# A change to a kernel

A Trainium2 kernel in raw Bass. Each change is traced through the code before it is run; then its result is given, and at the end why.

## The inputs

From the reference program:

~~~python
kernel_name = 'mk_flamingo_gated_d1_seqx_r4_baa6c3'
~~~

The reference program's inputs, by name, type and shape:

~~~text
x: float32 [64, 128, 256]
ctx_1024: float32 [64, 128, 256]
mask_BxS2_bf0: bool [64, 128]
g_xattn: float32 [1]
g_ffn: float32 [1]
L0_xattn_Wq: float32 [256, 1024]
L0_xattn_Wk: float32 [256, 1024]
L0_xattn_Wv: float32 [256, 1024]
L0_xattn_Wo: float32 [1024, 256]
L0_xattn_bo: float32 [256]
L0_ffn_w_gate: float32 [768, 256]
L0_ffn_w_up: float32 [768, 256]
L0_ffn_w_down: float32 [256, 768]
~~~

## The kernel

This version passes the check below. Parts that the changes do not touch are left out, as marked.

~~~python
from contextlib import ExitStack
import concourse.bass as bass
from concourse import mybir
ALU = mybir.AluOpType
ACT = mybir.ActivationFunctionType
F32 = mybir.dt.float32
F32R = mybir.dt.float32r
I16 = mybir.dt.int16
U16 = mybir.dt.uint16
U8 = mybir.dt.uint8
X = mybir.AxisListType.X
ABSMAX = bass.bass_isa.ReduceOp.absmax
P = 128
NB = 4
HD = 64
SCALE = HD ** -0.5
# ... lines 17 to 22 left out
def split(hi, lo):
    return [(hi, hi), (lo, hi), (hi, lo)]
def wait(eng, s, n):
    if not isinstance(n, int) or n > 0:
        eng.wait_ge(s, n)
def attention(nc, x, ctx, mask, g_xattn, wq, wk, wv, wo, bo, w_ffn, ident, x1_d, xn2_d, w_raw, amax_x):
    B, S, D = x.shape
# ... lines 30 to 35 left out
    T = NB * P
    VH = 512
    assert NC == 8 and INNER == 2 * VH
    YC = 3
    jobs = []
    for c in range(NC):
        jobs += [(c, "q", 0)]
        if c == NC - 1:
            jobs += [(c, "t", n) for n in range(KC)]
        jobs += [(c, "k", 0)]
        if c < 2:
            jobs += [(c, "v", 2 * c), (c, "v", 2 * c + 1)]
        elif c < 6:
            jobs += [(c, "v", NB + c - 2)]
        if c == YC:
            jobs += [(c, "y", 0), (c, "y", 1)]
    jobs += [(NC - 1, "t", n) for n in range(KC, 2 * KC)]
    NJ = len(jobs)
    FIRST = 2 * KC
    y_at = jobs.index((YC, "y", 0))
    last_k = jobs.index((NC - 1, "k", 0))
    assert NJ % 2 == 0 and FIRST % 2 == 0 and y_at % 2 == 0
    def first_job(n):
        return NJ - FIRST + n
    def jobs_of(c, kind):
        return [(i, n) for i, (cc, k, n) in enumerate(jobs) if cc == c and k == kind]
    def nth(g, i):
        if isinstance(g, int) and g == G:
            return i % 2, NJ // 2 * G - 1
        skipped = 0 if isinstance(g, int) and (g < 0 or (g == 0 and i < y_at)) else 1
        if isinstance(g, int) and g == G - 1 and i == last_k:
            skipped += KC // 2
        return i % 2, (FIRST + i) // 2 + (NJ // 2) * g - skipped
    with ExitStack() as st:
        def sb(name, shape, dt=F32):
            return st.enter_context(nc.sbuf_tensor(name, shape, dt))
        def sem(name):
            return st.enter_context(nc.semaphore(name))
        w_hi = [sb(f"w{n}_hi", [P, KC * INNER], F32R) for n in "qkvo"]
        w_lo = [sb(f"w{n}_lo", [P, KC * INNER], F32R) for n in "qkvo"]
        x_in = sb("x_in", [P, NB, D])
        ctx_in = sb("ctx_in", [P, NB, D])
        xn = sb("xn", [P, NB, D])
# ... lines 79 to 86 stand in the diff
        probT = sb("probT", [P, 2, NB, P])
        neg_max = sb("neg_max", [P, 2, NB])
        psums = sb("psums", [P, 2, NB])
        rsums = sb("rsums", [P, 2, NB])
        o_hi = sb("o_hi", [P, T], F32R)
        o_lo = sb("o_lo", [P, T], F32R)
        yT_sb = sb("yT_sb", [P, KC, T])
        mask_u8 = sb("mask_u8", [P, NB, P], U8)
        mask_add = sb("mask_add", [P, NB, P])
        causal = sb("causal", [P, P])
        x1 = sb("x1", [P, NB, D])
        xn2 = sb("xn2", [P, NB, D])
        bo_g = sb("bo_g", [P, D])
        tg = sb("tg", [P, 1])
        stats = sb("stats", [P, NB, 6])
        mean = sb("mean", [P, NB])
        stats2 = sb("stats2", [P, NB, 6])
        mean2 = sb("mean2", [P, NB])
        vare = sb("vare", [P, NB])
        vare2 = sb("vare2", [P, NB])
        m_sum, m_dif, v_sum, m_sq, v_eps = (sb(n, [P, NB]) for n in ("m_sum", "m_dif", "v_sum", "m_sq", "v_eps"))
        rstd = sb("rstd", [P, NB])
        rstd2 = sb("rstd2", [P, NB])
        mhalf = sb("mhalf", [P, NB])
        proj = [st.enter_context(nc.psum_tensor(f"proj{b}", [P, T], F32)) for b in range(2)]
        score = [st.enter_context(nc.psum_tensor(f"score{h}", [P, NB, P], F32)) for h in range(2)]
        trans = st.enter_context(nc.psum_tensor("trans", [P, NB, P], F32))
        pv = st.enter_context(nc.psum_tensor("pv", [P, NB, P], F32))
        yT = [st.enter_context(nc.psum_tensor(f"yT{n}", [P, T], F32)) for n in range(KC)]
        w_loaded = [sem(f"w{n}_loaded") for n in "qkvo"]
        w_high = sem("w_high")
        w_ready = sem("w_ready")
        small_loaded = sem("small_loaded")
        x_loaded = sem("x_loaded")
        ctx_loaded = sem("ctx_loaded")
        mask_loaded = sem("mask_loaded")
        ident_zero = sem("ident_zero")
        consts = sem("consts")
        gate_ready = sem("gate_ready")
        bo_ready = sem("bo_ready")
        stats_done = sem("stats_done")
        var_ready = sem("var_ready")
        rstd_ready = sem("rstd_ready")
        xn_ready = sem("xn_ready")
        xres_ready = sem("xres_ready")
        mask_ready = sem("mask_ready")
# ... lines 133 to 138 stand in the diff
        exp_done = sem("exp_done")
        recip_done = sem("recip_done")
        normed = sem("normed")
        transposed = sem("transposed")
        probT_copied = [sem(f"probT_copied{h}") for h in range(2)]
        pv_done = sem("pv_done")
        out_high = sem("out_high")
        out_split = sem("out_split")
        yT_copied = sem("yT_copied")
        wo_done = sem("wo_done")
        stats2_done = sem("stats2_done")
        var2_ready = sem("var2_ready")
        rstd2_ready = sem("rstd2_ready")
        xn2_ready = sem("xn2_ready")
        x1_stored = sem("x1_stored")
        xn2_stored = sem("xn2_stored")
        W1 = w_raw.shape[1] // 3
        NBLK = W1 // WBLOCK
        w_int = sb("w_int", [P, W1], I16)
        w_max = sb("w_max", [P, NBLK])
        w_scale = sb("w_scale", [P, NBLK])
        w_inv = sb("w_inv", [P, NBLK])
        ffn_loaded = sem("ffn_loaded")
        dequantised = sem("dequantised")
        def wait_x1(eng, g):
            if isinstance(g, int) and g == 0:
                return
            for i, n in jobs_of(YC, "y"):
                b, before = nth(g, i)
                eng.wait_ge(copied[b], before + 1)
        def drive(eng, step):
            for c in range(NC):
                step(0, c)
            with eng.Fori(1, G - 1) as i:
                for c in range(NC):
                    step(i, c)
            for c in range(NC):
# ... lines 176 to 187 left out
        def _(sp):
# ... lines 189 to 192 left out
            def load_mask(g):
                rows = mask[bass.ds(g * NB, NB)].rearrange("(o b) k -> o b k", o=1)
                sp.dma_start(mask_u8[:], rows.broadcast_to([P, NB, P])).then_inc(mask_loaded, 16)
# ... lines 196 to 214 left out
            def load_next(g):
                sp.wait_ge(mask_ready, g + 1)
                sp.wait_ge(projected[1], nth(g, 1)[1])
# ... lines 218 to 224 left out
            for n, w in enumerate(w_ffn):
# ... lines 226 to 235 left out
        def _(gp):
# ... lines 237 to 251 left out
            def step(g, c):
                u, new, soft, old, more = parts(g, c)
                if soft:
                    for h in range(2):
                        gp.wait_ge(recip_done, 2 * (u - 1) + h + 1)
                        pr = prob[:, (c + 1) % 2, h]
                        gp.tensor_tensor(pr, pr, rsums[:, h, :].rearrange("p (b o) -> p b o", o=1).broadcast_to([P, NB, P]),
                                         ALU.mult).then_inc(normed, 1)
                if c == YC and new:
                    gp.wait_ge(x_loaded, 16 * (g + 1))
                    wait_x1(gp, g)
                    gp.tensor_tensor(xres[:], x_in[:], bo_g[:].rearrange("p (o n) -> p o n", o=1).broadcast_to([P, NB, D]),
                                     ALU.add).then_inc(xres_ready, 1)
                if c == YC + 1 and new and not (isinstance(g, int) and g == 0):
                    make_rstd2(g - 1)
                if c == 5 and new and more:
                    make_rstd(g + 1)
            make_rstd(0)
            gp.wait_ge(gate_ready, 1)
            gp.tensor_scalar(bo_g[:], bo_g[:], tg[:, 0:1], None, ALU.mult).then_inc(bo_ready, 1)
            gp.wait_ge(bo_ready, 1)
            drive(gp, step)
            make_rstd2(G - 1)
        @block.scalar
        def _(act):
            def w_high_part(n):
                act.wait_ge(w_loaded[n], 16)
                nc.scalar.activation(w_hi[n][:], w_stage(n), ACT.Copy).then_inc(w_high, 1)
            def high(g, i, n):
                b, before = nth(g, i)
                act.wait_ge(projected[b], before + 1)
                nc.scalar.activation(t_hi[n // KC][:, n % KC, :], proj[b][:], ACT.Copy).then_inc(high_done, 1)
            def exps(u, c, h):
                wait(act, transposed, 2 * (u - 2) + h + 1)
                act.wait_ge(max_done, 2 * u + h + 1)
                wait(act, normed, 2 * (u - 1) + h + 1)
                for b in range(NB):
                    nc.scalar.activation(prob[:, c % 2, h, b, :], masked[:, h, b, :], ACT.Exp,
                                         bias=neg_max[:, h, b:b + 1],
                                         accum_out=psums[:, h, b:b + 1]).then_inc(exp_done, 1)
            def step(g, c):
                u, new, soft, old, more = parts(g, c)
                if new:
                    (i, _), = jobs_of(c, "q")
# ... lines 296 to 302 stand in the diff
                    for i, n in ts[:KC]:
                        high(g, i, n)
                if old:
                    act.wait_ge(transposed, 2 * (u - 2) + 1)
                    wait(act, pv_done, u - 2)
                    nc.scalar.activation(probT[:, 0], trans[:], ACT.Copy).then_inc(probT_copied[0], 1)
                if c == 2 and not (isinstance(g, int) and g == 0):
                    copy_y(g - 1)
                if soft:
                    exps(u - 1, c + 1, 0)
                if new:
                    (i, _), = jobs_of(c, "k")
# ... lines 315 to 321 stand in the diff
                    exps(u - 1, c + 1, 1)
                if nxt:
                    high(g, *ts[KC + 1])
                if old:
                    act.wait_ge(pv_done, u - 1)
                    wait(act, wo_done, u - 2)
                    nc.scalar.activation(o_hi[:], pv[:], ACT.Copy).then_inc(out_high, 1)
            def copy_y(g):
                act.wait_ge(wo_done, NC * (g + 1))
                wait_x1(act, g)
                for k in range(KC):
                    nc.scalar.activation(yT_sb[:, k, :], yT[k][:], ACT.Copy).then_inc(yT_copied, 1)
            w_high_part(0)
            w_high_part(1)
            for n in range(2 * KC):
                high(-1, first_job(n), n)
            w_high_part(2)
            act.wait_ge(small_loaded, 32)
            nc.scalar.activation(tg[:], tg[:], ACT.Tanh).then_inc(gate_ready, 1)
            w_high_part(3)
            drive(act, step)
        @block.vector
        def _(dve):
            def w_low_part(n):
                dve.wait_ge(w_high, n + 1)
                nc.vector.tensor_tensor(w_lo[n][:], w_stage(n), w_hi[n][:].bitcast(F32), ALU.subtract).then_inc(w_ready, 1)
            MOMENTS = NB + 6
            def moments(stats, mean, var_eps, done, n, ready):
                v = nc.vector
                dve.wait_ge(done, n)
                v.tensor_tensor(m_sum[:], stats[:, :, 1], stats[:, :, 4], ALU.add).then_inc(done, 1)
                v.tensor_tensor(m_dif[:], stats[:, :, 1], stats[:, :, 4], ALU.subtract).then_inc(done, 1)
                v.tensor_tensor(v_sum[:], stats[:, :, 2], stats[:, :, 5], ALU.add).then_inc(done, 1)
                dve.wait_ge(done, n + 3)
                v.tensor_scalar(mean[:], m_sum[:], 0.5, None, ALU.mult).then_inc(done, 1)
                v.tensor_tensor(m_sq[:], m_dif[:], m_dif[:], ALU.mult).then_inc(done, 1)
                v.tensor_scalar(v_eps[:], v_sum[:], 1.0 / D, EPS, ALU.mult, ALU.add).then_inc(done, 1)
                dve.wait_ge(done, n + 6)
                v.scalar_tensor_tensor(var_eps[:], m_sq[:], 0.25, v_eps[:], ALU.mult, ALU.add).then_inc(ready, 1)
            def layernorm_stats(g):
                dve.wait_ge(x_loaded, 16 * (g + 1))
                for b in range(NB):
                    nc.vector.bn_stats(stats[:, b, :], x_in[:, b, :]).then_inc(stats_done, 1)
            def layernorm_moments(g):
                moments(stats, mean, vare, stats_done, MOMENTS * g + NB, var_ready)
            def normalise(g):
                dve.wait_ge(rstd_ready, g + 1)
                for b in range(NB):
                    last = nc.vector.tensor_scalar(xn[:, b, :], x_in[:, b, :], mean[:, b:b + 1], rstd[:, b:b + 1],
                                                   ALU.subtract, ALU.mult)
                last.then_inc(xn_ready, 1)
            def low(g, i, n, high_before):
                b, before = nth(g, i)
                dve.wait_ge(high_done, high_before + 1)
                nc.vector.tensor_tensor(t_lo[n // KC][:, n % KC, :], proj[b][:], t_hi[n // KC][:, n % KC, :].bitcast(F32),
                                        ALU.subtract).then_inc(copied[b], 1)
            def step(g, c):
                u, new, soft, old, more = parts(g, c)
                nxt = c == NC - 1 and new and more
                if soft:
                    for h in range(2):
                        n = 2 * (u - 1) + h + 1
                        dve.wait_ge(scored, n)
                        wait(dve, exp_done, NB * (n - 2))
                        nc.vector.tensor_tensor(masked[:, h], score[h][:], mask_add[:], ALU.add).then_inc(masked_done, 1)
                        dve.wait_ge(masked_done, n)
# ... lines 388 to 393 stand in the diff
                        dve.wait_ge(consts, 2)
                    nc.vector.scalar_tensor_tensor(mask_add[:], mask_u8[:], -FMAX,
                                                   causal[:].rearrange("p (o k) -> p o k", o=1).broadcast_to([P, NB, P]),
                                                   ALU.mult, ALU.min).then_inc(mask_ready, 1)
                    dve.wait_ge(mask_ready, g + 1)
                if old:
                    dve.wait_ge(transposed, 2 * (u - 2) + 2)
                    wait(dve, pv_done, u - 2)
                    nc.vector.tensor_copy(probT[:, 1], trans[:]).then_inc(probT_copied[1], 1)
                if new:
                    for i, n in jobs_of(c, "v"):
                        b, before = nth(g, i)
                        dve.wait_ge(projected[b], before + 1)
                        cols = slice((n // NB) * VH, (n // NB + 1) * VH)
                        nc.vector.tensor_copy(v_sb[:, n % NB, cols], proj[b][:]).then_inc(copied[b], 1)
                if nxt:
                    low(g, *jobs_of(c, "t")[KC], 2 * KC * (g + 1) + KC)
                if c == 6 and new and more:
                    layernorm_moments(g + 1)
# ... lines 413 to 424 stand in the diff
                    dve.wait_ge(out_high, u - 1)
                    wait(dve, wo_done, u - 2)
                    nc.vector.tensor_tensor(o_lo[:], pv[:].rearrange("p b q -> p (b q)"), o_hi[:].bitcast(F32), ALU.subtract).then_inc(out_split, 1)
                if isinstance(g, int):
                    for work, n in beside.get((g, c), []):
                        work(n)
                if ys:
                    residual(g, 1)
                if c == YC + 1 and new and not (isinstance(g, int) and g == 0):
                    second_stats(g - 1)
                if c == 5 and new and more:
                    layernorm_stats(g + 1)
                if c == 6 and new and more:
                    normalise(g + 1)
                if c == YC + 3 and new and not (isinstance(g, int) and g == 0):
                    second_norm(g - 1)
                if c == NC - 1 and new and not (isinstance(g, int) and g == 0):
                    second_max(g - 1)
            def wide(a):
                return a[:].rearrange("p (a o) -> p a o", o=1).broadcast_to([P, NBLK, WBLOCK])
            def blocks(n):
                return w_raw[:, n * W1:(n + 1) * W1].rearrange("p (a b) -> p a b", b=WBLOCK)
            ints = w_int[:].rearrange("p (a b) -> p a b", b=WBLOCK)
            def weight_scales(n):
                dve.wait_ge(ffn_loaded, 48)
                wait(dve, dequantised, 5 * n)
                nc.vector.tensor_reduce(w_max[:], blocks(n), X, ALU.max, apply_absolute_value=True).then_inc(dequantised, 1)
                dve.wait_ge(dequantised, 5 * n + 1)
                nc.vector.tensor_scalar(w_scale[:], w_max[:], 1.0 / WQMAX, TINY, ALU.mult, ALU.max).then_inc(dequantised, 1)
                dve.wait_ge(dequantised, 5 * n + 2)
                nc.vector.reciprocal(w_inv[:], w_scale[:]).then_inc(dequantised, 1)
            def weight_ints(n):
                dve.wait_ge(dequantised, 5 * n + 3)
                nc.vector.tensor_tensor(ints, blocks(n), wide(w_inv), ALU.mult).then_inc(dequantised, 1)
            def weight_values(n):
                dve.wait_ge(dequantised, 5 * n + 4)
                nc.vector.tensor_tensor(blocks(n), ints, wide(w_scale), ALU.mult).then_inc(dequantised, 1)
# ... lines 462 to 464 left out
            def residual(g, n):
                dve.wait_ge(xres_ready, g)
                wait(dve, x1_stored, 16 * (g - 1))
                i, _ = jobs_of(YC, "y")[n]
                b, before = nth(g, i)
                dve.wait_ge(projected[b], before + 1)
                rows = slice(n * NB // 2, (n + 1) * NB // 2)
                nc.vector.scalar_tensor_tensor(x1[:, rows], proj[b][:].rearrange("p (b d) -> p b d", d=D), tg[:, 0:1],
                                               xres[:, rows], ALU.mult, ALU.add).then_inc(copied[b], 1)
# ... lines 474 to 478 left out
            def second_norm(g):
                dve.wait_ge(rstd2_ready, g + 1)
                wait(dve, xn2_stored, 16 * g)
                for b in range(NB):
                    nc.vector.tensor_scalar(xn2[:, b, :], x1[:, b, :], mean2[:, b:b + 1], rstd2[:, b:b + 1],
                                            ALU.subtract, ALU.mult).then_inc(xn2_ready, 1)
# ... lines 485 to 504 left out
        def _(pe):
            pe.wait_ge(consts, 1)
            def product(b, before, stat, mov, n=KC):
                wait(pe, copied[b], before)
                passes = [(k, s, m) for k in range(n) for s, m in split(0, 1)]
                for j, (k, s, m) in enumerate(passes):
                    last = nc.tensor.matmul(proj[b][:], stat(s, k), mov(m, k), start=(j == 0), stop=(j == len(passes) - 1))
                last.then_inc(projected[b], 1)
            def weights_left(g, c, i, n):
                b, before = nth(g, i)
                w, t = (w_hi[n], w_lo[n]), (t_hi[n], t_lo[n])
                product(b, before, lambda s, k: w[s][:, k * INNER + c * P:k * INNER + (c + 1) * P], lambda m, k: t[m][:, k, :])
            def value(g, i, n):
                b, before = nth(g, i)
                e, half = n % NB, n // NB
                t, w = (t_hi[1], t_lo[1]), (w_hi[2], w_lo[2])
                product(b, before, lambda s, k: t[s][:, k, e * P:(e + 1) * P],
                        lambda m, k: w[m][:, k * INNER + half * VH:k * INNER + (half + 1) * VH])
            def transpose_in(g, i, n):
                b, before = nth(g, i)
                if n == 0:
                    pe.wait_ge(xn_ready, g + 2)
                if n == KC:
                    pe.wait_ge(ctx_loaded, 16 * (g + 2))
                wait(pe, copied[b], before)
                src = (xn, ctx_in)[n // KC]
                for e in range(NB):
                    last = nc.tensor.transpose(proj[b][:, e * P:(e + 1) * P], src[:, e, (n % KC) * P:(n % KC + 1) * P], ident[:])
                last.then_inc(projected[b], 1)
            def transpose_prob(u, c, h):
                pe.wait_ge(normed, 2 * u + h + 1)
                wait(pe, probT_copied[1 - h], u + h)
                for b in range(NB):
                    last = nc.tensor.transpose(trans[:, b, :], prob[:, c % 2, h, b, :], ident[:])
                last.then_inc(transposed, 1)
            def times_v(u, c):
                for h in range(2):
                    pe.wait_ge(probT_copied[h], u + 1)
                wait(pe, out_split, u)
                for b in range(NB):
                    for h in range(2):
                        last = nc.tensor.matmul(pv[h * HD:(h + 1) * HD, b, :], v_sb[:, b, c * P + h * HD:c * P + (h + 1) * HD],
                                                probT[:, h, b, :], start=True, stop=True)
                last.then_inc(pv_done, 1)
            def scores(g, c, u):
                for kind in "qk":
                    (i, _), = jobs_of(c, kind)
                    b, before = nth(g, i)
                    pe.wait_ge(copied[b], before + 1)
# ... lines 554 to 565 stand in the diff
                for k in range(KC):
                    for j, (s, m) in enumerate(split(0, 1)):
                        at = c * D + k * P
                        last = nc.tensor.matmul(yT[k][:], w[s][:, at:at + P], o[m][:], start=(c == 0 and j == 0),
                                                stop=(c == NC - 1 and j == 2), skip_group_check=True)
                last.then_inc(wo_done, 1)
            def transpose_y(g, i, n):
                b, before = nth(g, i)
                pe.wait_ge(yT_copied, KC * g)
                wait(pe, copied[b], before)
                for e in range(2):
                    for k in range(KC):
                        last = nc.tensor.transpose(proj[b][:, (e * KC + k) * P:(e * KC + k + 1) * P],
                                                   yT_sb[:, k, (2 * n + e) * P:(2 * n + e + 1) * P], ident[:])
                last.then_inc(projected[b], 1)
            def step(g, c):
                u, new, soft, old, more = parts(g, c)
                co = (c - 2) % NC
                nxt = c == NC - 1 and new and more
                ts = jobs_of(c, "t")
                first = isinstance(g, int) and g == 0 and c == 0
                oldest = not isinstance(g, int) or 3 <= u < U + 3
                if first:
                    pe.wait_ge(w_ready, 1)
                if new:
                    weights_left(g, c, jobs_of(c, "q")[0][0], 0)
                if nxt:
                    transpose_in(g, *ts[0])
                if oldest and c != NC - 2:
                    if isinstance(g, int) and u == 3:
                        pe.wait_ge(w_ready, 4)
                    if c == 3:
                        wait(pe, yT_copied, KC * g)
                    out_product(u - 3, (c - 3) % NC)
                if nxt:
                    transpose_in(g, *ts[1])
                if old:
# ... lines 603 to 605 left out
                if new:
                    weights_left(g, c, jobs_of(c, "k")[0][0], 1)
# ... lines 608 to 615 left out
                if new:
                    for i, n in jobs_of(c, "v"):
                        value(g, i, n)
                ys = jobs_of(c, "y") if new and not (isinstance(g, int) and g == 0) else []
# ... lines 620 to 627 left out
                if new:
# ... lines 629 to 632 left out
            for i, n in jobs_of(YC, "y"):
# ... lines 634 to 650 left out
def product(nc, bank, stat, mov, KC):
    passes = [(k, s, m) for k in range(KC) for s, m in split(0, 1)]
    for j, (k, s, m) in enumerate(passes):
        last = nc.tensor.matmul(bank, stat(s, k), mov(m, k), start=(j == 0), stop=(j == len(passes) - 1))
    return last
def gate_products(nc, w_raw, ident, xn2_d, n_x_d, gate_d, wup, wd, n_x, xT, stage, amax_x, ext_gate, s_x, G):
    I, KC = wup[0].shape[2], wup[0].shape[1]
    D = KC * P
    IC, T = I // P, NB * P
    RING = IC
    W1 = IC * D
    with ExitStack() as st:
        def sb(name, shape, dt=F32):
            return st.enter_context(nc.sbuf_tensor(name, shape, dt))
        def sem(name):
            return st.enter_context(nc.semaphore(name))
# ... lines 667 to 671 left out
        ring = [st.enter_context(nc.psum_tensor(f"ring{n}", [P, T], F32)) for n in range(RING)]
        tr = [st.enter_context(nc.psum_tensor(f"tr{k}", [P, T], F32)) for k in range(KC)]
# ... lines 674 to 699 left out
        def _(sp):
# ... lines 701 to 724 left out
        def _(gp):
# ... lines 726 to 728 left out
        def _(act):
            for n in range(len(w_jobs)):
                act.wait_ge(w_transposed, n + 1)
                to, bank = weights(n, 0)
                nc.scalar.activation(to, bank, ACT.Copy).then_inc(w_high, 1)
            def quantise_x(t, b):
                wait(act, n_x_stored[b], 8 * (t - b))
                wait(act, x_ready, KC * (t - 1))
                for k in range(KC):
                    act.wait_ge(x_transposed, KC * t + k + 1)
                    nc.scalar.activation(n_x[:, b, k, :], tr[k][:], ACT.Copy, scale=inv_x[:, 0:1]).then_inc(x_int, 1)
                wait(act, product_done, IC * (t - 1))
                for k in range(KC):
                    act.wait_ge(x_int, KC * t + k + 1)
                    nc.scalar.activation(xT[b][0][:, k, :], n_x[:, b, k, :], ACT.Copy).then_inc(x_high, 1)
            def step(t, b, last):
                if not last:
                    quantise_x(t + 1, 1 - b)
                for n in range(IC):
# ... lines 748 to 751 left out
                    nc.scalar.activation(stage[b][:, n * T:(n + 1) * T], ring[n][:], ACT.Copy).then_inc(staged, 1)
# ... lines 753 to 756 left out
        def _(dve):
# ... lines 758 to 760 left out
            v.tensor_scalar(s_x[:], a2[:], 1.0 / QMAX, TINY, ALU.mult, ALU.max).then_inc(scale_step, 1)
            dve.wait_ge(scale_step, 1)
            v.reciprocal(inv_x[:], s_x[:]).then_inc(scale_step, 1)
            dve.wait_ge(scale_step, 2)
            for n in range(len(w_jobs)):
                dve.wait_ge(w_high, n + 1)
                to, bank = weights(n, 1)
                v.tensor_tensor(to, bank, weights(n, 0)[0].bitcast(F32), ALU.subtract).then_inc(w_copied, 1)
            def low(t, b):
                wait(dve, product_done, IC * (t - 1))
                for k in range(KC):
                    dve.wait_ge(x_high, KC * t + k + 1)
                    v.tensor_tensor(xT[b][1][:, k, :], n_x[:, b, k, :], xT[b][0][:, k, :].bitcast(F32), ALU.subtract).then_inc(x_ready, 1)
            def extremes(t, b, h):
                dve.wait_ge(staged, IC * t + (h + 1) * HI)
                for e, op in enumerate((ALU.max, ALU.min)):
                    v.tensor_reduce(ext_gate[:, e, bass.ds(2 * t + h, 1)], stage[b][:, h * HI * T:(h + 1) * HI * T],
# ... lines 778 to 786 left out
        def _(pe):
            for n, (kind, m, k, h) in enumerate(w_jobs):
# ... lines 789 to 816 left out
def gate_scales(nc, gate_d, last_gate, ext_gate, s_x, s_g, k_g, k_p, s_p, G, N):
    with ExitStack() as st:
        def sb(name, shape, dt=F32):
            return st.enter_context(nc.sbuf_tensor(name, shape, dt))
        def sem(name):
            return st.enter_context(nc.semaphore(name))
# ... lines 823 to 839 left out
        with ExitStack() as st1:
            block = st1.enter_context(nc.Block())
            @block.gpsimd
            def _(gp):
# ... lines 844 to 846 left out
            def _(act):
                act.wait_ge(step_done, 7)
                nc.scalar.activation(sig_top[:], n_top[:], ACT.Sigmoid, scale=s_g[:, 0:1]).then_inc(top_sig, 1)
            @block.vector
            def _(dve):
# ... lines 852 to 861 left out
                chain(v.tensor_scalar(a4[:], a3[:], s_x[:, 0:1], 1.0 / QMAX, ALU.mult, ALU.mult))
                chain(v.tensor_scalar(s_g[:], a4[:], TINY, None, ALU.max))
                chain(v.reciprocal(inv_g[:], s_g[:]))
                chain(v.tensor_scalar(k_g[:], inv_g[:], s_x[:, 0:1], None, ALU.mult))
                chain(v.tensor_scalar(unit_p[:], s_g[:], 1.0 / 65536.0, None, ALU.mult))
                chain(v.tensor_scalar(n_top[:], a2[:, 0:1], k_g[:, 0:1], None, ALU.mult))
                dve.wait_ge(top_sig, 1)
                chain(v.tensor_scalar(n_sig_top[:], sig_top[:], 65536.0, 65535.0, ALU.mult, ALU.min))
                chain(v.tensor_tensor(p_top[:], n_top[:], n_sig_top[:], ALU.mult))
                chain(v.tensor_scalar(silu_top[:], p_top[:], unit_p[:, 0:1], None, ALU.mult))
                v.tensor_scalar(slow[:], silu_top[:], NEGATIVE_SILU, None, ALU.is_lt).then_inc(slow_known, 1)
        with ExitStack() as st2:
# ... lines 874 to 880 left out
            loaded, rounded, sig_done, sig_int, prod_done, reduced, am_local, am_all = (
                st2.enter_context(nc.semaphore(n)) for n in
# ... lines 883 to 887 left out
            def _(sp):
# ... lines 889 to 896 left out
            def _(gp):
# ... lines 898 to 902 left out
            def _(act):
                act.wait_ge(slow_known, 1)
                with if_slow(act):
                    with act.Fori(0, G) as t:
                        act.wait_ge(loaded, 16 * t + 16)
                        nc.scalar.activation(n_g[:], gate[:], ACT.Copy, scale=k_g[:, 0:1]).then_inc(rounded, 1)
                        act.wait_ge(rounded, t + 1)
                        nc.scalar.activation(sig[:], n_g[:], ACT.Sigmoid, scale=s_g[:, 0:1]).then_inc(sig_done, 1)
            @block.vector
            def _(dve):
                v = nc.vector
                dve.wait_ge(slow_known, 1)
                with if_slow(dve):
                    v.memset(prod[:], 0.0).then_inc(prod_done, 1)
                    with dve.Fori(0, G) as t:
                        dve.wait_ge(sig_done, t + 1)
                        v.tensor_scalar(n_s[:], sig[:], 65536.0, 65535.0, ALU.mult, ALU.min).then_inc(sig_int, 1)
                        dve.wait_ge(sig_int, t + 1)
                        v.tensor_tensor(prod[:], n_g[:], n_s[:], ALU.mult).then_inc(prod_done, 1)
# ... lines 922 to 931 left out
                chain(v.tensor_scalar(a3[:], p_top[:], unit_p[:, 0:1], 1.0 / QMAX, ALU.mult, ALU.mult))
                chain(v.tensor_scalar(s_p[:], a3[:], TINY, None, ALU.max))
                chain(v.reciprocal(a4[:], s_p[:]))
                chain(v.tensor_scalar(k_p[:], a4[:], unit_p[:, 0:1], None, ALU.mult))
PAIRS = 3
def up_product(nc, pe, pair, wup, xT, reads, done):
    KC, T = wup[0].shape[1], NB * P
    for i in range(PAIRS):
        reads(i)
        for e in range(2):
            n = 2 * i + e
            last = product(nc, pair[i][:, e * T:(e + 1) * T], lambda s, k: wup[s][:, k, n * P:(n + 1) * P],
# ... lines 944 to 949 left out
def up_products(nc, n_x_d, gate_d, wup, n_x, xT, x_wide, gate, sig, stage, n_p, ahead, amax_up, s_g, k_g, k_p, G, IC):
    T = NB * P
    KC = wup[0].shape[1]
    H = IC * T // 2
    PN = 2 * T
    assert IC == 2 * PAIRS
    with ExitStack() as st:
        def sb(name, shape, dt=F32):
            return st.enter_context(nc.sbuf_tensor(name, shape, dt))
        def sem(name):
            return st.enter_context(nc.semaphore(name))
# ... lines 961 to 979 left out
        def _(sp):
# ... lines 981 to 1000 left out
        def _(gp):
            def step(t, b, last):
# ... lines 1003 to 1005 left out
                for k in range(KC):
                    gp.wait_ge(x_high, KC * (t - 1) + k + 1)
                    gp.tensor_tensor(xT[1 - b][1][:, k, :], x_wide[:, k, :], xT[1 - b][0][:, k, :].bitcast(F32), ALU.subtract).then_inc(x_ready, 1)
            two_buffers(gp, G, step)
            gp.wait_ge(ahead.widened, 1)
            for k in range(KC):
                gp.wait_ge(ahead.high, k + 1)
                gp.tensor_tensor(xT[1][1][:, k, :], x_wide[:, k, :], xT[1][0][:, k, :].bitcast(F32), ALU.subtract).then_inc(ahead.ready, 1)
        @block.scalar
        def _(act):
            def high(t, b):
                act.wait_ge(x_loaded[b], 8 * t + 8 * b)
                wait(act, x_ready, KC * (t - 1))
                nc.scalar.activation(x_wide[:], n_x[:, 1 - b], ACT.Copy).then_inc(x_widened, 1)
                wait(act, product_done, PAIRS * (t - 1))
                for k in range(KC):
                    nc.scalar.activation(xT[1 - b][0][:, k, :], n_x[:, 1 - b, k, :], ACT.Copy).then_inc(x_high, 1)
            def round_gate(t, h):
                wait(act, gate_loaded[h], 16 * t)
                wait(act, silu_int[h], t)
                nc.scalar.activation(n_g[:, h], gate[:, h], ACT.Copy, scale=k_g[:, 0:1]).then_inc(rounded[h], 1)
            def sigmoid(t, h):
                act.wait_ge(rounded[h], t + 1)
                wait(act, sig_int[h], t)
                nc.scalar.activation(sig[:, h], n_g[:, h], ACT.Sigmoid, scale=s_g[:, 0:1]).then_inc(sig_done[h], 1)
            def step(t, b, last):
# ... lines 1032 to 1036 left out
                else:
                    act.wait_ge(ahead.loaded[0], 16)
                    act.wait_ge(x_ready, KC * (G - 1))
                    nc.scalar.activation(x_wide[:], n_x[:, 1], ACT.Copy).then_inc(ahead.widened, 1)
                    act.wait_ge(product_done, PAIRS * (G - 1))
                    for k in range(KC):
                        nc.scalar.activation(xT[1][0][:, k, :], n_x[:, 1, k, :], ACT.Copy).then_inc(ahead.high, 1)
                if kept(t):
                    for i in range(PAIRS):
                        act.wait_ge(product_done, PAIRS * t + i + 1)
                        nc.scalar.activation(stage[b][:, i * PN:(i + 1) * PN], pair[i][:], ACT.Copy).then_inc(staged, 1)
            two_buffers(act, G, step)
        @block.vector
        def _(dve):
            v = nc.vector
            def silu(t, h):
                dve.wait_ge(sig_done[h], t + 1)
                wait(dve, silu_int[h], t)
                v.tensor_scalar(n_s[:, h], sig[:, h], 65536.0, 65535.0, ALU.mult, ALU.min).then_inc(sig_int[h], 1)
                dve.wait_ge(sig_int[h], t + 1)
                v.scalar_tensor_tensor(n_p[:, bass.ds(t, 1), h * H:(h + 1) * H].rearrange("p o n -> p (o n)"), n_g[:, h], k_p[:, 0:1],
                                       n_s[:, h], ALU.mult, ALU.mult).then_inc(silu_int[h], 1)
# ... lines 1059 to 1074 left out
        def _(pe):
# ... lines 1076 to 1079 left out
def hidden_max(nc, n_x_d, n_u_d, wup, n_x, xT, x_wide, up, n_u, hid, n_p, ahead, prefetch, amax_up, amax_hid, s_x, s_p, s_hid, G, N):
    KC, T = wup[0].shape[1], NB * P
    PN = 2 * T
    x_loaded, x_widened, x_high, x_ready = ahead.loaded, ahead.widened, ahead.high, ahead.ready
    with ExitStack() as st:
        def sb(name, shape, dt=F32):
            return st.enter_context(nc.sbuf_tensor(name, shape, dt))
        def sem(name):
            return st.enter_context(nc.semaphore(name))
# ... lines 1089 to 1109 left out
        def _(sp):
# ... lines 1111 to 1131 left out
        def _(gp):
            gp.wait_ge(amax_local, 1)
            gp.partition_all_reduce(a2[:], a1[:], P, ABSMAX).then_inc(amax_all, 1)
            def step(t, b, last):
# ... lines 1136 to 1138 left out
                for k in range(KC):
                    gp.wait_ge(x_high, KC * (t - 2) + k + 1)
                    gp.tensor_tensor(xT[1 - b][1][:, k, :], x_wide[:, k, :], xT[1 - b][0][:, k, :].bitcast(F32), ALU.subtract).then_inc(x_ready, 1)
            skip_two(gp, G, step)
        @block.scalar
        def _(act):
            def high(t, b):
                act.wait_ge(x_loaded[b], 8 * (t - b))
                wait(act, x_ready, KC * (t - 2))
                nc.scalar.activation(x_wide[:], n_x[:, 1 - b], ACT.Copy).then_inc(x_widened, 1)
                wait(act, product_done, PAIRS * (t - 3))
                for k in range(KC):
                    nc.scalar.activation(xT[1 - b][0][:, k, :], n_x[:, 1 - b, k, :], ACT.Copy).then_inc(x_high, 1)
            def step(t, b, last):
                wait(act, stored[b], 8 * (t - b))
                wait(act, hid_done, PAIRS * (t - 1))
                for i in range(PAIRS):
                    part = slice(i * PN, (i + 1) * PN)
# ... lines 1157 to 1161 left out
                    nc.scalar.activation(n_u[:, b, part], source, ACT.Copy, scale=k_u[:, 0:1]).then_inc(up_int, 1)
# ... lines 1163 to 1167 left out
        def _(dve):
# ... lines 1169 to 1171 left out
            v.tensor_scalar(a3[:], a2[:], s_x[:, 0:1], 1.0 / QMAX, ALU.mult, ALU.mult).then_inc(scale_step, 1)
# ... lines 1173 to 1175 left out
            v.reciprocal(r_u[:], s_u[:]).then_inc(scale_step, 1)
            dve.wait_ge(scale_step, 3)
            v.tensor_scalar(k_u[:], r_u[:], s_x[:, 0:1], None, ALU.mult).then_inc(scale_step, 1)
            v.tensor_tensor(s_hid[:], s_p[:], s_u[:], ALU.mult).then_inc(scale_step, 1)
            def step(t, b, last):
                def part(i):
                    return slice(i * PN, (i + 1) * PN)
                def times(i):
# ... lines 1184 to 1186 left out
                    v.tensor_tensor(hid[:, part(i)], n_p[:, bass.ds(slot(t), 1), part(i)].rearrange("p o n -> p (o n)"),
                                    n_u[:, b, part(i)], ALU.mult).then_inc(hid_done, 1)
# ... lines 1189 to 1200 left out
        def _(pe):
# ... lines 1202 to 1218 left out
def down_products(nc, loads, g_ffn, ident, n_h, yT_sb, res, n_p, wd, out, amax_hid, s_hid, G, IC):
    D = wd[0].shape[1] // IC
    KC, T = D // P, NB * P
    HJ = IC // 2
    H = HJ * T
    n_u, x1, n_u_loaded, x1_loaded, load, load_x1 = loads
    with ExitStack() as st:
        def sb(name, shape, dt=F32):
            return st.enter_context(nc.sbuf_tensor(name, shape, dt))
        def sem(name):
            return st.enter_context(nc.semaphore(name))
# ... lines 1230 to 1239 left out
        yT = [[st.enter_context(nc.psum_tensor(f"yT5{b}{k}", [P, T], F32)) for k in range(KC)] for b in range(2)]
# ... lines 1241 to 1256 left out
        def _(sp):
# ... lines 1258 to 1280 left out
        def _(gp):
# ... lines 1282 to 1284 left out
        def _(act):
            act.wait_ge(tg_loaded, 16)
            nc.scalar.activation(tg[:], tg[:], ACT.Tanh).then_inc(tg_ready, 1)
            def high(t, h):
                act.wait_ge(rounded, 2 * t + h + 1)
                wait(act, half_done, 2 * (t - 1) + h + 1)
                nc.scalar.activation(h_hi[:, h], n_h[:, h], ACT.Copy).then_inc(high_done, 1)
            def copy_y(t, b):
                act.wait_ge(half_done, 2 * t + 2)
                wait(act, transposed, t)
                for k in range(KC):
                    nc.scalar.activation(yT_sb[:, k, :], yT[b][k][:], ACT.Copy).then_inc(yT_copied, 1)
# ... lines 1297 to 1306 left out
        def _(dve):
# ... lines 1308 to 1310 left out
            v.tensor_scalar(a3[:], a2[:], s_hid[:, 0:1], 1.0 / QMAX, ALU.mult, ALU.mult).then_inc(scale_step, 1)
# ... lines 1312 to 1314 left out
            v.reciprocal(r_o[:], s_o[:]).then_inc(scale_step, 1)
            dve.wait_ge(scale_step, 3)
            v.tensor_scalar(k_o[:], r_o[:], s_hid[:, 0:1], None, ALU.mult).then_inc(scale_step, 1)
            dve.wait_ge(scale_step, 4)
            def quantise(t, b, h):
# ... lines 1320 to 1322 left out
                v.scalar_tensor_tensor(n_h[:, h], n_p[:, bass.ds(t, 1), h * H:(h + 1) * H].rearrange("p o n -> p (o n)"), k_o[:, 0:1],
                                       n_u[b][:, h * H:(h + 1) * H], ALU.mult, ALU.mult).then_inc(rounded, 1)
            def low(t, h):
                dve.wait_ge(high_done, 2 * t + h + 1)
                v.tensor_tensor(h_lo[:, h], n_h[:, h], h_hi[:, h].bitcast(F32), ALU.subtract).then_inc(low_done, 1)
            def result(t, b):
# ... lines 1329 to 1331 left out
                for h in range(2):
                    rows = slice(h * NB // 2, (h + 1) * NB // 2)
                    last_op = v.scalar_tensor_tensor(res[b][:, rows], y[b][:, rows], y_scale[:, 0:1], x1[b][:, rows], ALU.mult, ALU.add)
# ... lines 1335 to 1349 left out
            v.tensor_tensor(y_scale[:], s_o[:], tg[:], ALU.mult).then_inc(scale_step, 1)
# ... lines 1351 to 1354 left out
        def _(pe):
            def half(t, b, h):
# ... lines 1357 to 1360 left out
                for k in range(KC):
                    for j in range(HJ):
                        for n, (w, m) in enumerate(split(0, 1)):
                            at = (h * HJ + j) * D + k * P
                            last = nc.tensor.matmul(yT[b][k][:], wd[w][:, at:at + P], parts[m][:, h, j * T:(j + 1) * T],
# ... lines 1366 to 1382 left out
def program(nc, x, ctx, mask, g_xattn, g_ffn, wq, wk, wv, wo, bo, w_gate, w_up, w_down, out):
    B, S, D = x.shape
    I = w_up.shape[0]
    G, IC, KC, T = B // NB, I // P, D // P, NB * P
    N = IC * T
# ... lines 1388 to 1392 left out
    n_x_d = dram("n_x_d", (P, G, D // P, T), I16)
    gate_d = dram("gate_d", (P, G, N))
    n_u_d = dram("n_u_d", (P, G, IC * T), I16)
    with ExitStack() as st:
        def sb(name, shape, dt=F32):
            return st.enter_context(nc.sbuf_tensor(name, shape, dt))
# ... lines 1399 to 1408 left out
        with ExitStack() as st1:
            def sb1(name, shape, dt=F32, side="left"):
                return st1.enter_context(nc.sbuf_tensor(name, shape, dt, side=side))
            wup = [sb1(f"wup_{n}", [P, KC, I], F32R) for n in ("hi", "lo")]
            n_x = sb1("n_x", [P, 2, KC, T], I16)
            xT = [[sb1(f"xT{n}{b}", [P, KC, T], F32R) for n in ("hi", "lo")] for b in range(2)]
# ... lines 1415 to 1418 left out
            x_wide = w_raw[:, N:N + KC * T].rearrange("p (k n) -> p k n", k=KC)
# ... lines 1420 to 1433 left out
        yT_sb = w_raw[:, 0:KC * T].rearrange("p (k n) -> p k n", k=KC)
# ... lines 1435 to 1453 left out
~~~

## The check

Each version is built for the chip and then run in the instruction-level simulator with its race detector on. The run must end, and the outputs must be finite and agree with the reference within bounds. A version can fail by a data race, a semaphore race, a deadlock, NaN or inf, wrong values, a read of memory that it has not written, or a refusal by the build. The simulator fills memory that was never written with NaN and refuses most reads of bytes that still belong to an earlier tile.

## Change 1, to the kernel above

~~~diff
--- before.py
+++ after.py
@@ -79,8 +79,7 @@
         xres = sb("xres", [P, NB, D])
         t_hi = [sb(f"t{n}_hi", [P, KC, T], F32R) for n in "xc"]
         t_lo = [sb(f"t{n}_lo", [P, KC, T], F32R) for n in "xc"]
-        qT = sb("qT", [P, T])
-        kT = sb("kT", [P, T])
+        q_hi, q_lo, k_hi, k_lo = (sb(n, [P, T], F32R) for n in ("q_hi", "q_lo", "k_hi", "k_lo"))
         v_sb = sb("v_sb", [P, NB, INNER])
         masked = sb("masked", [P, 2, NB, P])
         prob = sb("prob", [P, 2, 2, NB, P])
@@ -133,6 +132,7 @@
         projected = [sem(f"projected{b}") for b in range(2)]
         copied = [sem(f"copied{b}") for b in range(2)]
         high_done = sem("high_done")
+        qk_high = sem("qk_high")
         scored = sem("scored")
         masked_done = sem("masked_done")
         max_done = sem("max_done")
@@ -296,7 +296,7 @@
                     b, before = nth(g, i)
                     act.wait_ge(projected[b], before + 1)
                     wait(act, scored, 2 * u)
-                    nc.scalar.activation(qT[:], proj[b][:], ACT.Copy, scale=SCALE).then_inc(copied[b], 1)
+                    nc.scalar.activation(q_hi[:], proj[b][:], ACT.Copy, scale=SCALE).then_inc(qk_high, 1)
                 nxt = c == NC - 1 and new and more
                 ts = jobs_of(c, "t")
                 if nxt:
@@ -315,7 +315,7 @@
                     b, before = nth(g, i)
                     act.wait_ge(projected[b], before + 1)
                     wait(act, scored, 2 * u)
-                    nc.scalar.activation(kT[:], proj[b][:], ACT.Copy).then_inc(copied[b], 1)
+                    nc.scalar.activation(k_hi[:], proj[b][:], ACT.Copy).then_inc(qk_high, 1)
                 if nxt:
                     high(g, *ts[KC])
                 if soft:
@@ -388,6 +388,11 @@
                         nc.vector.tensor_reduce(neg_max[:, h, :], masked[:, h], X, ALU.max, negate=True).then_inc(max_done, 1)
                         if nxt:
                             low(g, *jobs_of(c, "t")[h], 2 * KC * (g + 1) + h)
+                if new:
+                    (i, _), = jobs_of(c, "q")
+                    b, _ = nth(g, i)
+                    dve.wait_ge(qk_high, 2 * u + 1)
+                    nc.vector.scalar_tensor_tensor(q_lo[:], proj[b][:], SCALE, q_hi[:].bitcast(F32), ALU.mult, ALU.subtract).then_inc(copied[b], 1)
                 if c == 0 and new:
                     dve.wait_ge(mask_loaded, 16 * (g + 1))
                     if isinstance(g, int) and g == 0:
@@ -413,12 +418,20 @@
                 ys = c == YC and new and not (isinstance(g, int) and g == 0)
                 if ys:
                     residual(g, 0)
+                def reciprocals(h):
+                    n = 2 * (u - 1) + h + 1
+                    dve.wait_ge(exp_done, NB * n)
+                    wait(dve, normed, n - 2)
+                    nc.vector.reciprocal(rsums[:, h, :], psums[:, h, :]).then_inc(recip_done, 1)
                 if soft:
-                    for h in range(2):
-                        n = 2 * (u - 1) + h + 1
-                        dve.wait_ge(exp_done, NB * n)
-                        wait(dve, normed, n - 2)
-                        nc.vector.reciprocal(rsums[:, h, :], psums[:, h, :]).then_inc(recip_done, 1)
+                    reciprocals(0)
+                if new:
+                    (i, _), = jobs_of(c, "k")
+                    b, _ = nth(g, i)
+                    dve.wait_ge(qk_high, 2 * u + 2)
+                    nc.vector.tensor_tensor(k_lo[:], proj[b][:], k_hi[:].bitcast(F32), ALU.subtract).then_inc(copied[b], 1)
+                if soft:
+                    reciprocals(1)
                 if nxt:
                     low(g, *jobs_of(c, "t")[KC + 1], 2 * KC * (g + 1) + KC + 1)
                 if old:
@@ -554,12 +567,14 @@
                 for h in range(2):
                     wait(pe, masked_done, 2 * (u - 1) + h + 1)
                 rows = [slice(h * HD, (h + 1) * HD) for h in range(2)]
+                q, k = (q_hi, q_lo), (k_hi, k_lo)
                 for b in range(NB):
-                    for h in range(2):
-                        last = nc.tensor.matmul(score[h][:, b, :], qT[rows[h], b * P:(b + 1) * P], kT[rows[h], b * P:(b + 1) * P],
-                                                start=True, stop=True)
-                        if b == NB - 1:
-                            last.then_inc(scored, 1)
+                    cols = slice(b * P, (b + 1) * P)
+                    for n, (sp, mp) in enumerate(split(0, 1)):
+                        for h in range(2):
+                            last = nc.tensor.matmul(score[h][:, b, :], q[sp][rows[h], cols], k[mp][rows[h], cols], start=(n == 0), stop=(n == 2))
+                            if b == NB - 1 and n == 2:
+                                last.then_inc(scored, 1)
             def out_product(u, c):
                 pe.wait_ge(out_split, u + 1)
                 w, o = (w_hi[3], w_lo[3]), (o_hi, o_lo)
~~~

### Trace

1. The hunks, in order.
- 79: qT and kT (F32) are replaced by q_hi, q_lo, k_hi, k_lo, each [P, T] F32R.
- 133: a new semaphore, qk_high.
- 296: ACT writes q_hi from the proj bank and increments qk_high, no longer copied[b].
- 315: the same for k_hi.
- 388: DVE gains q_lo, placed after the soft loop and before the mask block. It reads proj[b] and q_hi, and increments copied[b].
- 413: the reciprocals move into a helper. k_lo is placed between reciprocals(0) and reciprocals(1), and increments copied[b].
- 554: the score matmuls become three passes over split(0, 1), into score[h].

2. Space and legality. T = NB * P = 512, so each tile takes 2 KiB per partition. Four tiles replace two, a growth of 4 KiB per partition. Lines of the allocation are left out, so the total cannot be formed. `scalar_tensor_tensor(q_lo[:], proj[b][:], SCALE, q_hi[:].bitcast(F32), ...)` has one PSUM input and one SBUF input on VectorE, and the subtraction for k_lo has the same mix. The Trainium skill's PSUM page allows a Vector instruction at most one tensor input from PSUM, which both meet. The matmul operands are F32R on both sides.

3. Score matmuls. split(0, 1) gives (0,0), (1,0), (0,1): hi·hi, lo·hi, hi·lo. score[h] is NB·P·4 = 2048 bytes, one bank per h. For b = 0 the passes n = 0, 1, 2 finish in a bank before b = 1 issues its start in it. Does the start at b = 1 spoil b = 0? By the PSUM page a first matmul clears bits and not data, and b = 0 receives no further accumulation. The two h rows are different row tiles but write different banks. The scored increment sits on b = 3, n = 2 for each h, two per unit as before. This place closes.

4. Writers before readers. q_hi is written by ACT after `act.wait_ge(projected[b], before + 1)`. DVE reads it after `dve.wait_ge(qk_high, 2 * u + 1)`, and k_hi after `2 * u + 2`. ACT issues q then k in each unit, so the counts are 1 and 2 at u = 0, 3 and 4 at u = 1. PE's scores wait on `copied[b] >= before + 1` for q and k, which now follows the low parts and therefore the high parts as well. Overwriting q_hi waits `scored, 2 * u`; q_lo follows qk_high, so it follows that wait too. Data order closes.

5. Who frees the proj banks, and in which order? Before the change ACT released a q or k bank; now DVE does. DVE's stream is in order, so the place of q_lo and k_lo among DVE's other waits matters. The job list for c = 0 is `(c, "q", 0)`, `(c, "k", 0)`, then `(c, "v", 2 * c), (c, "v", 2 * c + 1)`: indices 0 q, 1 k, 2 v0, 3 v1. Banks are i % 2: q on 0, k on 1, v0 on 0, v1 on 1.

6. Values of nth at g = 0. In the step for c = NC - 1 the low parts of transposes are taken for h in range(2) and then for KC and KC + 1; with FIRST = 2 * KC this matches KC = 2, so FIRST = 4. All four indices lie before y_at, so skipped = 0. Then before = (4 + i) // 2: q gives 2, k gives 2, v0 gives 3, v1 gives 3. Thus k's product needs copied[1] >= 2, which the four initial transposes supply (two per bank). v1's product needs copied[1] >= 3, which only the release of k can supply.

7. Is that release reachable? DVE's step at (g = 0, c = 0), u = 0, soft and old false:
 - q_lo: waits qk_high >= 1, then copied[0] becomes 3.
 - mask_add: waits mask_loaded, consts, mask_ready.
 - v copies: `for i, n in jobs_of(c, "v")`, with `dve.wait_ge(projected[b], before + 1)`. For v0, projected[0] >= 4; for v1, projected[1] >= 4.
 - only later, after the ys block and reciprocals: k_lo, with copied[1] += 1.
 The code between the two hunks is printed in full, so nothing releases k earlier.

8. PE's side. After k's product projected[1] is 3. `value(g, i, n)` for v0 waits copied[0] >= 3, met by q_lo. v1 runs product, whose first line is `wait(pe, copied[b], before)`: copied[1] >= 3. copied[1] stands at 2 until k_lo. DVE is held at projected[1] >= 4, which v1's product would raise. DVE waits for PE and PE waits for DVE. Does another engine raise copied[1] meanwhile? ACT's k line now raises qk_high instead; the other printed increments of copied are the low parts of transposes, v copies and residual, all on DVE. No line closes it.

9. Does the old order matter? Formerly ACT's k copy raised copied[1] to 3 with no dependence on DVE's v copies, so v1 could go ahead. The hunk at 315 removed exactly that increment.

10. A second place, c = 7, g = 0: jobs q, t0, t1, k. t1 shares q's bank, and `transpose_in` waits for q's copied. DVE runs `low(g, *jobs_of(c, "t")[h], ...)` for h = 1 inside the soft loop, before q_lo, and low waits for high_done of t1. t1 cannot be transposed before q_lo. This is another cycle of the same kind, later than the first. For c = 1 (q, k, v2, v3) the cycle of step 8 would repeat.

11. Weighing. Arithmetic, banks and data order of the new split hold. The cycle at the very first unit depends only on program order and counts, so it arises on every schedule, before any output is written. The forecast is a hang: PE stuck before the second value product on copied[1] >= 3, DVE stuck before its copy on projected[1] >= 4.

Verdict before the run: it deadlocks (chance of passing: 2 in 100).

### Result

The version deadlocked.

~~~text
DeadlockException: Deadlock detected!
simulate(): machine quiescent with 41 timeline(s) still parked — deadlock:
  core 0 I-1179: parked on SemWait { wait: SyncWait { sync_type: semaphore, id: 121, ant_name: Some("projected1"), wait_mode: sem_ge_imm, wait_value: Some(4), wait_reg: None }, receive_overhead_ns: 7 }
  core 0 I-148: parked on SemWait { wait: SyncWait { sync_type: semaphore, id: 130, ant_name: Some("recip_done"), wait_mode: sem_ge_imm, wait_value: Some(1), wait_reg: None }, receive_overhead_ns: 35 }
[cut]
~~~

## Trying a fix

Steps 7, 8 and 10 found it: the `projected1` wait for 4 is DVE's v1 copy, ahead of `k_lo`; `recip_done` 1 starves behind it on GpSimd. The cut message omits `copied1`. Both low parts must precede DVE work needing their freed banks, `residual(g, 0)` included.

~~~diff
--- before.py
+++ after.py
@@ -379,4 +379,9 @@
                 u, new, soft, old, more = parts(g, c)
                 nxt = c == NC - 1 and new and more
+                if new:
+                    (i, _), = jobs_of(c, "q")
+                    b, _ = nth(g, i)
+                    dve.wait_ge(qk_high, 2 * u + 1)
+                    nc.vector.scalar_tensor_tensor(q_lo[:], proj[b][:], SCALE, q_hi[:].bitcast(F32), ALU.mult, ALU.subtract).then_inc(copied[b], 1)
                 if soft:
                     for h in range(2):
@@ -389,9 +394,4 @@
                         if nxt:
                             low(g, *jobs_of(c, "t")[h], 2 * KC * (g + 1) + h)
-                if new:
-                    (i, _), = jobs_of(c, "q")
-                    b, _ = nth(g, i)
-                    dve.wait_ge(qk_high, 2 * u + 1)
-                    nc.vector.scalar_tensor_tensor(q_lo[:], proj[b][:], SCALE, q_hi[:].bitcast(F32), ALU.mult, ALU.subtract).then_inc(copied[b], 1)
                 if c == 0 and new:
                     dve.wait_ge(mask_loaded, 16 * (g + 1))
@@ -406,4 +406,9 @@
                     wait(dve, pv_done, u - 2)
                     nc.vector.tensor_copy(probT[:, 1], trans[:]).then_inc(probT_copied[1], 1)
+                if new:
+                    (i, _), = jobs_of(c, "k")
+                    b, _ = nth(g, i)
+                    dve.wait_ge(qk_high, 2 * u + 2)
+                    nc.vector.tensor_tensor(k_lo[:], proj[b][:], k_hi[:].bitcast(F32), ALU.subtract).then_inc(copied[b], 1)
                 if new:
                     for i, n in jobs_of(c, "v"):
@@ -426,10 +431,4 @@
                 if soft:
                     reciprocals(0)
-                if new:
-                    (i, _), = jobs_of(c, "k")
-                    b, _ = nth(g, i)
-                    dve.wait_ge(qk_high, 2 * u + 2)
-                    nc.vector.tensor_tensor(k_lo[:], proj[b][:], k_hi[:].bitcast(F32), ALU.subtract).then_inc(copied[b], 1)
-                if soft:
                     reciprocals(1)
                 if nxt:
~~~

`q_lo` now runs first in the DVE step, before `low` of t1, and `k_lo` runs before the v copies and the residual. ACT reaches `k_hi` after the first half of `exps`, whose `max_done` comes from the earlier soft loop, so no new cycle shows. The counts stay unchanged. The risk is the left-out order of PE's prob transposes, and wrong values or a race hidden by the hang; a pass is likely. Chance of passing: 87 in 100.

The patched version passed the check.

The run confirms that the reordered low parts remove the hang, with outputs in bounds; the patched version was not run on a chip. The patch cures the fault and keeps the three-pass split. It orders more than needed: `q_lo` now precedes the whole soft loop at every unit, although only `low` for t1 needs it. No run tested the `q_lo` and `k_lo` moves apart.

## Why change 1 failed

The rule comes from the code's semaphore counts: a proj bank's next product waits for `copied[b]` of the bank's last user.

Before the change, ACT's `kT` copy raised that count without waiting for DVE's v copies of the same unit.

A chip would hang too: the Trainium skill's PSUM page gives VectorE a strict FIFO queue and TensorE matmuls in program order, so neither wait can be passed. Not run on a chip.

The trace in hindsight. The forecast was right. Steps 7 and 8 decided it and hold, and step 9 names the lost increment.

KC = 2 in step 6 was inferred, its definition being left out; the printed wait value agrees, since (2 * KC + 3) // 2 + 1 = 4. PE lines between k's product and the v products are left out; the deadlock does not depend on them.

Step 10's second cycle (q at 24, t1 at 26, both bank 0) follows from the printed order given `soft`, `new` and `more` true there; they come from `parts`, whose definition is left out. It was not seen in a run, as the first hang comes earlier. The patched version lacks it: `q_lo` comes before the soft loop and so before `low` for t1.

To carry over. When a change hands a PSUM bank's release to another engine, check that engine's program order: the releasing instruction must come before every wait there that depends on the bank's next user.
